# A change to a kernel

A Trainium2 kernel in Tile for eight cores. Each change is traced through the code before it is run; then its result is given, and at the end why.

## The inputs

From the reference program:

~~~python
kernel_name = 'mk_adaln_d1_jaxref_r4_0a29e5'
_drawn_inputs = setup_float32
def setup_float32(seed: int=0):
    np.random.seed(seed)
    _w = jnp.asarray
    def _L0_attn_setup():
        import jax, jax.numpy as jnp
        import numpy as np
        B, C, L = (64, 128, 1024)
        key = jax.random.key(0)
        x = jax.random.normal(key, (B, C, L), dtype=jnp.float32)
        return {'x': x}
    _L0_attn_in = _L0_attn_setup()
    def _L0_ffn_setup():
        import jax, jax.numpy as jnp
        import numpy as np
        D_MODEL = 1024
        D_FF = 2752
        key = jax.random.key(0)
        k1, k2, k3, k4 = jax.random.split(key, 4)
        x = jax.random.normal(k1, (2, 512, D_MODEL), dtype=jnp.float32)
        W_gate = jax.random.normal(k2, (D_FF, D_MODEL), dtype=jnp.float32) * D_MODEL ** (-0.5)
        W_up = jax.random.normal(k3, (D_FF, D_MODEL), dtype=jnp.float32) * D_MODEL ** (-0.5)
        W_down = jax.random.normal(k4, (D_MODEL, D_FF), dtype=jnp.float32) * D_FF ** (-0.5)
        return {'x': x, 'W_gate': W_gate, 'W_up': W_up, 'W_down': W_down}
    _L0_ffn_in = _L0_ffn_setup()
    _L0_c = _w((lambda *s: np.random.randn(*s).astype(np.float32) * 0.05)(2, 1024))
    _L0_wmod = _w((lambda *s: np.random.randn(*s).astype(np.float32) * 0.05)(1024, 6 * 1024) * 1024 ** (-0.5))
    _d = {'L0_attn_x': _L0_attn_in['x'], 'L0_ffn_W_gate': _L0_ffn_in['W_gate'], 'L0_ffn_W_up': _L0_ffn_in['W_up'], 'L0_ffn_W_down': _L0_ffn_in['W_down'], 'L0_c': _L0_c, 'L0_wmod': _L0_wmod}
    _x0 = _d['L0_attn_x']
    _d['L0_attn_x'] = jax.random.normal(jax.random.fold_in(jax.random.key(0), 1), (2, 2048, 1024), dtype=_x0.dtype)
    del _x0
    return _d
def setup_float32(seed=0):
    import zlib
    import numpy as np
    out = dict(_drawn_inputs(seed))
    spreads = {}
    factors = {}
    for name, (base, spread) in spreads.items():
        noise = np.random.default_rng([zlib.crc32(name.encode()), seed]).standard_normal(out[name].shape)
        drawn = base * np.exp(spread * noise) if base else spread * noise
        out[name] = jnp.asarray(drawn.astype(out[name].dtype))
    for name, factor in factors.items():
        out[name] = (out[name] * factor).astype(out[name].dtype)
    return out
def setup_inputs():
    return {k: jnp.asarray(v).astype(jnp.bfloat16) for k, v in setup_float32(0).items()}
~~~

## The kernel

This version passes the check below.

~~~python
import numpy as np
import concourse.bass as bass
import concourse.tile as tile
from concourse import mybir
from concourse.masks import make_identity
from concourse.replica_groups import get_cc_xor_peer_info
ALL = ("core_a", "core_b", "hbm")
BF = mybir.dt.bfloat16
F32 = mybir.dt.float32
ACTF = mybir.ActivationFunctionType
ALU = mybir.AluOpType
GROUPS = [list(range(8))]
NB = 8
NJ = 21
LEFT = 64
CHUNKS = [[0, 1], [2, 3, 4], [5, 6, 7, 8, 9], [10, 11, 12, 13, 14], [15, 16, 17, 18, 19, 20, 21]]
WDCH = [list(range(0, 11)), list(range(11, 22))]
def input_shard_spec():
    return {
        "L0_attn_x": (None, ALL, None),
        "L0_ffn_W_gate": (None, ALL),
        "L0_ffn_W_up": (None, ALL),
        "L0_ffn_W_down": (ALL, None),
    }
def kernel(tc, ins, outs):
    nc = tc.nc
    x_d = ins["L0_attn_x"]
    wg_d = ins["L0_ffn_W_gate"]
    wu_d = ins["L0_ffn_W_up"]
    wd_d = ins["L0_ffn_W_down"]
    c_d = ins["L0_c"]
    wm_d = ins["L0_wmod"]
    out = outs[0]
    sel_d = nc.inline_tensor(np.kron(np.eye(2), np.tile(np.eye(5), (8, 1))).astype(np.float32), name="sel_tab")
    hl_d = nc.inline_tensor(np.kron(np.eye(8), np.tile(np.eye(2), (2, 1))).astype(np.float32), name="hl_tab")
    big = tc.tile_pool(name="big", bufs=1)
    per = tc.tile_pool(name="per", bufs=1)
    wrk = tc.tile_pool(name="wrk", bufs=3)
    with big as big, per as per, wrk as wrk, tc.tile_pool(name="drp", bufs=1, space=bass.MemoryType.DRAM) as drp:
        A0 = 0
        B0 = 45056
        C0 = B0 + 47104
        D0 = C0 + 22528
        E0 = D0 + 5120
        F0 = E0 + 8192
        H20 = F0 + 11008
        X10 = H20 + 8192
        XK0 = X10 + 8192
        def tl(pool, shape, dt, name, **k):
            return pool.tile(shape, dt, name=name, **k)
        ch_cols = [sum(256 if j < NJ else 128 for j in ch) for ch in CHUNKS]
        ch_off = [A0, A0 + 8192, A0 + 20480, B0, B0 + 20480]
        st_off = [0, 1024, 2560, 5120, 7680]
        V, SC, GP, PE = nc.vector, nc.scalar, nc.gpsimd, nc.tensor
        SC.preload_act_table_set("natural_log_exp_and_others")
        xs = tl(big, [128, 4, 1024], BF, "xs", offset=B0)
        for i in (0, 2, 1, 3):
            (nc.sync if i < 2 else SC).dma_start(xs[:, i, :], x_d[i // 2, (i % 2) * 128:(i % 2 + 1) * 128, :])
        pid = nc.sync.partition_id()
        c_sb = tl(per, [16, 128], BF, "c_sb")
        SC.dma_start(c_sb[:], c_d[:, :].rearrange("b (k p) -> (b k) p", p=128))
        sel = tl(per, [80, 10], F32, "sel")
        hl = tl(per, [32, 16], F32, "hl")
        selb = tl(per, [80, 10], BF, "selb")
        SC.dma_start(sel[:], sel_d[:, :])
        SC.dma_start(hl[:], hl_d[:, :])
        wm = [tl(big, [128, 8, 384], BF, f"wm{h}", offset=B0 + 8192 + 6144 * h) for h in range(2)]
        def load_wm(h):
            for u in range(2):
                nc.sync.dma_start(
                    wm[h][:, 4 * u:4 * u + 4, :],
                    wm_d[512 * u:512 * (u + 1), bass.ds(pid * 384 + 3072 * h, 384)].rearrange("(k p) c -> p k c", p=128))
        NE = 5
        wgu_e = [tl(big, [128, NE * 128], BF, f"w_e{u}", offset=D0 + 2560 * u) for u in range(2)]
        LN = NJ - 2 * NE
        LR = NJ - NE
        w_c1 = [tl(big, [128, NE * 4, 32], BF, f"w_c1{u}", offset=B0 + 20480 + 1280 * u) for u in range(2)]
        w_lt = [tl(big, [128, LN * 4, 32], BF, f"w_lt{u}", offset=B0 + 23040 + 2816 * u) for u in range(2)]
        w_lf = [tl(big, [128, 2, 32], BF, f"w_lf{u}", offset=B0 + 28672 + 128 * u) for u in range(2)]
        wd_e = tl(big, [128, 4, NE * 32], BF, "wd_e", offset=C0 + 12288)
        wd_r = tl(big, [128, 4, LR * 32], BF, "wd_r", offset=C0 + 12288 + 1280)
        wd_lf = tl(big, [128, 4, 32], BF, "wd_lf", offset=C0 + 12288 + 5376)
        def load_early(j0, j1):
            for w_sb, w_d in zip(wgu_e, (wg_d, wu_d)):
                v = w_d[0:NE * 128, :].rearrange("(p j) d -> p j d", j=NE)
                nc.sync.dma_start(w_sb[:, j0 * 128:j1 * 128].rearrange("p (j d) -> p j d", d=128), v[:, j0:j1, :])
        def load_squares(w_sb, w_d, j0, j1):
            v = w_d[NE * 128:NJ * 128, :].rearrange("(h r) d -> h r d", h=32)
            for i in range(4):
                nc.sync.dma_start(w_sb[32 * i:32 * i + 32], v[:, 4 * (j0 - NE):4 * (j1 - NE), 32 * i:32 * i + 32])
        def load_late():
            for w_sb, w_d in zip(w_c1, (wg_d, wu_d)):
                load_squares(w_sb, w_d, NE, 2 * NE)
            for w_sb, w_f, w_d in zip(w_lt, w_lf, (wg_d, wu_d)):
                load_squares(w_sb, w_d, 2 * NE, NJ)
                v = w_d[NJ * 128:2752, :].rearrange("(n h) d -> h n d", h=32)
                for i in range(4):
                    nc.sync.dma_start(w_f[32 * i:32 * i + 32], v[:, :, 32 * i:32 * i + 32])
            for i in range(4):
                for w_sb, o, n in ((wd_e, 0, NE * 32), (wd_r, NE * 128, LR * 32)):
                    nc.sync.dma_start(w_sb[32 * i:32 * i + 32], wd_d[:, o + n * i:o + n * (i + 1)].rearrange("(q a) f -> a q f", a=32))
            for i in range(4):
                nc.sync.dma_start(wd_lf[32 * i:32 * i + 32],
                                  wd_d[:, 2688 + 32 * (i % 2):2720 + 32 * (i % 2)].rearrange("(q a) f -> a q f", a=32))
        load_wm(0)
        load_early(0, NE)
        load_wm(1)
        ident = tl(per, [128, 128], BF, "ident")
        make_identity(nc, ident[:])
        oh = tl(per, [128, 64], BF, "oh")
        V.memset(oh[:], 0.0)
        V.memset(oh[:, 31:32], 1.0)
        ones = tl(per, [128, 128], BF, "ones")
        V.memset(ones[:], 1.0 / 1024.0)
        cst = tl(per, [128, 4, 128], BF, "cst")
        V.memset(cst[:], 0.0)
        for g in range(4):
            V.memset(cst[32 * g:32 * g + 32, g, :], 1.0 / 32.0)
        cse = tl(per, [128, 4, 128], BF, "cse")
        GP.memset(cse[:], 0.0)
        msk = tl(per, [128, 2], F32, "msk")
        for g in range(4):
            q = slice(32 * g, 32 * g + 32)
            GP.tensor_copy(cse[q, g, :].rearrange("p (r c) -> p r c", c=32),
                           ident[q, 32 * g:32 * g + 32].rearrange("p (r c) -> p r c", r=1).to_broadcast([32, 4, 32]))
            GP.tensor_scalar(msk[q, 0:1], ident[q, 32 * g + g // 2:32 * g + g // 2 + 1], -1.0, None, op0=ALU.mult)
            GP.tensor_copy(msk[q, 1:2], ident[q, 32 * g + 2 + g // 2:32 * g + 3 + g // 2])
        epst = tl(per, [128, 1], F32, "epst")
        V.memset(epst[:], 1e-5)
        stage = [tl(big, [128, ch_cols[i]], BF, f"stage{i}", offset=F0 + st_off[i]) for i in range(5)]
        stage_d = [tl(per, [128, 11, 128], BF, f"stage_d{i}") for i in range(2)]
        x1T = tl(big, [128, NB, 512], BF, "x1T", offset=X10)
        h2 = tl(big, [128, NB, 512], BF, "h2", offset=H20)
        strow = tl(big, [128, 2, 256], BF, "strow", offset=B0 + 36864)
        K1 = tl(per, [128, 3, 8], F32, "K1")
        K23 = tl(per, [128, 2, 3, 8], F32, "K23")
        K2, K3 = K23[:, 0], K23[:, 1]
        T = tl(per, [128, 4, 3, 8], F32, "T")
        K4 = T[:, 3]
        AS = tl(per, [128, 8, 32], BF, "AS")
        GP.memset(AS[:], 0.0)
        GP.memset(K23[:, 0, 2, :], 0.0)
        GP.memset(K23[:, 1, 0, :], 0.0)
        def first_chunk(i, alloc):
            pt = alloc([128, 1024], BF, "ptw")
            for n, (j, u) in enumerate((j, u) for j in CHUNKS[i] for u in range(2)):
                PE.transpose(pt[:, 128 * n:128 * n + 128], wgu_e[u][:, j * 128:(j + 1) * 128], ident[:])
            return lambda ev, a, b: ev(stage[i][:, a:b], pt[:, a:b])
        def turn_w(i, part=None):
            js = [j for j in CHUNKS[i] if j < NJ]
            src = w_c1 if i == 2 else w_lt
            o = js[0] - (NE if i == 2 else 2 * NE)
            dst = stage[i][:, 0:len(js) * 256].rearrange("p (j u h n) -> p j u n h", u=2, n=4, h=32)
            for n in range(*(part or (0, 2 * len(js)))):
                u, q = n // len(js), n % len(js)
                V.transpose(dst[:, q, u], src[u][:, 4 * (o + q):4 * (o + q) + 4, :])
            if len(js) < len(CHUNKS[i]):
                for u in range(2):
                    V.transpose(stage[i][:, len(js) * 256 + 64 * u:len(js) * 256 + 64 * u + 64],
                                w_lf[u][:].rearrange("p n d -> p (n d)"))
        def turn_wd(js):
            for j in js:
                if j < NE:
                    V.transpose(stage_d[j // 11][:, j % 11, :], wd_e[:].rearrange("p q (h j) -> p j q h", j=NE)[:, j])
                elif j < NJ:
                    V.transpose(stage_d[j // 11][:, j % 11, :],
                                wd_r[:].rearrange("p q (h j n) -> p j q h n", h=8, n=4)[:, j - NE])
                else:
                    V.transpose(stage_d[j // 11][:, j % 11, :], wd_lf[:].rearrange("p q h -> p (q h)"))
        wgu = [None] * 5
        def send_chunk(i):
            wgu[i] = tl(big, [128, 8, ch_cols[i]], BF, f"wgu{i}", offset=ch_off[i])
            with tc.collective(replica_groups=GROUPS, shared_outs=[wgu[i][:]], sems=1, stream=f"w{i % 2}") as cc:
                inc = cc.remote_dma_broadcast_einops(wgu[i][:], stage[i][:], remote_sem=cc.sems[0], repeat="R p f -> S p R f")
                cc.wait_inc(cc.sems[0], inc, acquire=[wgu[i][:]])
        psA = tc.tile_pool(name="psA", bufs=1, space=bass.MemoryType.PSUM)
        ET = mybir.EngineType
        sched = tc.manual_schedule(engines={ET.PE, ET.DVE, ET.Activation, ET.Pool})
        sched.__enter__()
        with psA as ps:
            def bank(tag, name, shape=(128, 512), dt=F32):
                return tl(ps, list(shape), dt, name, tag=tag, bufs=1)
            for t in ("x0", "x1", "x2", "x3", "ta", "tb", "ra", "rb"):
                bank(t, f"{t}_first")
            G0 = tl(per, [32, 384], F32, "modG0")
            open0 = tc.collective(replica_groups=GROUPS, shared_outs=[G0[:]], sems=1, stream="mod0")
            cc0 = open0.__enter__()
            z = tl(big, [128, 4, 1024], BF, "z", offset=B0 + 20480)
            mv = tl(per, [128, 4, 2], F32, "mv")
            rs = tl(per, [128, 4], F32, "rs")
            junk = tl(big, [128, 1024], BF, "junk", offset=C0 + 20480)
            nm = tl(per, [128, 2], F32, "nm")
            qaa = tl(big, [128, 2, 1024], BF, "qaa", offset=C0)
            qab = tl(big, [128, 2, 1024], BF, "qab", offset=C0 + 4096)
            qbb = tl(big, [128, 2, 1024], BF, "qbb", offset=C0 + 8192)
            st = [tl(per, [128, 2, 6], F32, f"st{i}") for i in range(4)]
            def bn(i, h):
                V.bn_stats(st[i][:, h, :], xs[:, i, 512 * h:512 * (h + 1)])
            def aggr(i):
                V.bn_aggr(mv[:, i, :], st[i][:].rearrange("p a b -> p (a b)"))
            def rstd(i, sc=1.0):
                SC.activation(rs[:, i:i + 1], mv[:, i, 1:2], ACTF.Ln, bias=epst[:], scale=sc)
                SC.activation(rs[:, i:i + 1], rs[:, i:i + 1], ACTF.Exp, scale=-0.5)
            def zap(i):
                V.tensor_scalar(z[:, i, :], xs[:, i, :], mv[:, i, 0:1], rs[:, i:i + 1], op0=ALU.subtract, op1=ALU.mult)
            sp = bank("x0", "sp")
            seen = [0]
            def tsum(q, t, src):
                for g in range(4):
                    PE.matmul(sp[32 * g:32 * g + 32, 0:256], oh[:, 31 - q:63 - q], src[:, t, 256 * g:256 * (g + 1)],
                              start=(seen[0] == 0), stop=(seen[0] == 9), tile_position=(0, 32 * g), skip_group_check=True)
                seen[0] += 1
            cT = tl(per, [128, 16], F32, "cT")
            th = tl(per, [128, 16], F32, "th")
            scT = tl(per, [128, 2, 16], BF, "scT")
            warm = bank("ta", "warm")
            for _ in range(8):
                PE.matmul(warm[:, 0:128], ident[:], ident[:], start=True, stop=True)
            ps_c = bank("tb", "ps_c", [128, 16], BF)
            PE.transpose(ps_c[:], c_sb[:], ident[0:16, 0:16])
            bn(0, 0)
            bn(0, 1)
            aggr(0)
            SC.activation(junk[:], xs[:, 2, :], ACTF.Copy, accum_out=nm[:, 0:1])
            SC.activation(nm[:, 1:2], nm[:, 0:1], ACTF.Copy, scale=-1.0 / 1024.0)
            rstd(0)
            bn(1, 0)
            GP.tensor_scalar(mv[:, 2, 0:1], nm[:, 0:1], 1.0 / 1024.0, None, op0=ALU.mult)
            SC.activation(th[:], ps_c[:], ACTF.Exp, scale=-1.0)
            SC.activation(junk[:], xs[:, 2, :], ACTF.Square, bias=nm[:, 1:2], accum_out=mv[:, 2, 1:2])
            bn(1, 1)
            aggr(1)
            zap(0)
            V.tensor_copy(cT[:], ps_c[:])
            GP.tensor_scalar(th[:], th[:], 1.0, None, op0=ALU.add)
            V.reciprocal(th[:], th[:])
            bn(3, 0)
            GP.tensor_tensor(th[:], th[:], cT[:], op=ALU.mult)
            GP.tensor_copy(scT[:, 0, :], th[:])
            GP.tensor_tensor(scT[:, 1, :], th[:], scT[:, 0, :], op=ALU.subtract)
            rstd(2, 1.0 / 1024.0)
            rstd(1)
            zap(2)
            GP.tensor_tensor(qbb[:, 0, :], z[:, 2, :], z[:, 2, :], op=ALU.mult)
            bn(3, 1)
            aggr(3)
            zap(1)
            SC.activation(qaa[:, 0, :], z[:, 0, :], ACTF.Square)
            rstd(3)
            V.tensor_tensor(qab[:, 0, :], z[:, 0, :], z[:, 2, :], op=ALU.mult)
            zap(3)
            V.tensor_tensor(qab[:, 1, :], z[:, 1, :], z[:, 3, :], op=ALU.mult)
            SA, CA, GA = range(3)
            scv = scT[:].rearrange("p u (b k) -> p (u b) k", k=8)
            small = bank("ra", "small")
            def mod_rows(h, copy):
                pm = small[:, 96 * h:96 * h + 96]
                for k in range(8):
                    for g in range(4):
                        PE.matmul(pm[32 * g:32 * g + 4, 0:96], scv[:, :, k], wm[h][:, k, 96 * g:96 * (g + 1)], start=(k == 0), stop=(k == 7),
                                  tile_position=(0, 32 * g), skip_group_check=True)
                row = tl(per, [4, 384], (F32, BF)[h], f"modrow{h}")
                parts = [lambda g=g, copy=copy: (copy or V.tensor_copy)(row[:, 96 * g:96 * g + 96], pm[32 * g:32 * g + 4, 0:96]) for g in range(4)]
                if copy is None:
                    return row, parts
                for f in parts:
                    f()
                return row
            def mod_send(h, row):
                if h == 0:
                    inc = cc0.remote_dma_broadcast_einops(G0[:], row[:], remote_sem=cc0.sems[0], repeat="R b f -> S (R b) f")
                    cc0.wait_inc(cc0.sems[0], inc, acquire=[G0[:]])
                    open0.__exit__(None, None, None)
                    return G0
                G = tl(per, [32, 384], BF, f"modG{h}")
                with tc.collective(replica_groups=GROUPS, shared_outs=[G[:]], sems=1, stream=f"mod{h}") as cc:
                    inc = cc.remote_dma_broadcast_einops(G[:], row[:], remote_sem=cc.sems[0], repeat="R b f -> S (R b) f")
                    cc.wait_inc(cc.sems[0], inc, acquire=[G[:]])
                return G
            hlb = tl(per, [32, 16], BF, "hlb")
            def mod_mm(h, G):
                pc = (small if h else bank("tb", "pc0"))[:, 192:240].rearrange("p (j c) -> p j c", j=3)
                for j in range(3):
                    PE.matmul(pc[:, j, :], G[:, j * 128:(j + 1) * 128], (hl, hlb)[h][:], start=True, stop=True)
                return pc
            def mod_take(h, pc, now=True):
                m = tl(per, [128, 2, 3, 8], F32, f"mod{h}")
                parts = [lambda b=b: V.tensor_copy(
                    m[:, b].rearrange("p c k -> p (c k)").rearrange("p (r j) -> p r j", j=3),
                    pc.rearrange("p j (r b) -> p b r j", b=2)[:, b]) for b in range(2)]
                if not now:
                    return m, parts
                for f in parts:
                    f()
                return m
            za, zb = z[:, 0:2, :], z[:, 2:4, :]
            ptz = {}
            def z_tr(blk, tag):
                pt = bank(tag, "ptz", [128, 2, 512], BF)
                for u in range(2):
                    for i in range(4):
                        PE.transpose(pt[:, u, i * 128:(i + 1) * 128], z[:, i, (blk + u) * 128:(blk + u + 1) * 128], ident[:])
                ptz[blk] = pt
            NP = 4
            xb = [None] * NB
            def base_x(k):
                xb[k] = bank(("x3", "x0", "x1", "x2", "tb", "ra", "ta", "rb")[k], f"xb{k}")
                for i in range(4):
                    PE.matmul(xb[k][:, i * 128:(i + 1) * 128], xs[:, i, k * 128:(k + 1) * 128], ident[:], start=(i == 0), stop=False,
                              skip_group_check=True)
            for _ in range(14):
                PE.matmul(warm[:, 0:128], ident[:], ident[:], start=True, stop=True)
            base_x(0)
            base_x(7)
            QAA, QAB, QBB, QZA, QZB = range(5)
            tsum(QZA, 0, za)
            tsum(QZB, 0, zb)
            mod_send(0, mod_rows(0, SC.copy))
            SC.activation(qaa[:, 1, :], z[:, 1, :], ACTF.Square)
            SC.activation(qbb[:, 1, 512:1024], z[:, 3, 512:1024], ACTF.Square)
            V.tensor_tensor(qbb[:, 1, 0:512], z[:, 3, 0:512], z[:, 3, 0:512], op=ALU.mult)
            tsum(QAA, 0, qaa)
            tsum(QZA, 1, za)
            ev0, ev1 = [first_chunk(i, lambda sh, dt, nm: bank(f"x{i + 1}", nm, sh, dt)) for i in range(2)]
            tsum(QAB, 0, qab)
            tsum(QBB, 0, qbb)
            tsum(QZB, 1, zb)
            z_tr(6, "ta")
            tsum(QAA, 1, qaa)
            tsum(QAB, 1, qab)
            tsum(QBB, 1, qbb)
            ev0(V.tensor_copy, 0, ch_cols[0])
            ev1(V.tensor_copy, 0, ch_cols[1])
            V.tensor_copy(selb[:], sel[:])
            GP.tensor_copy(hlb[:], hl[:])
            SC.copy(strow[:, 0, :], sp[:, 0:256])
            pc0 = mod_mm(0, G0)
            row1, rp = mod_rows(1, None)
            V.tensor_tensor(strow[:, 1, :], sp[:, 0:256], strow[:, 0, :], op=ALU.subtract)
            stG = [tl(big, [80, 512], BF, f"stG{x}", offset=E0 + 1024 * x) for x in range(2)]
            with tc.collective(replica_groups=GROUPS, shared_outs=[q[:] for q in stG], sems=1, stream="stat") as cc:
                inc = 0
                for g in range(4):
                    inc += cc.remote_dma_broadcast_einops(
                        stG[g // 2][40 * (g % 2):40 * (g % 2) + 40, :], strow[32 * g:32 * g + 5].rearrange("p u f -> p (u f)"),
                        remote_sem=cc.sems[0], repeat="R q f -> S (R q) f")
                cc.wait_inc(cc.sems[0], inc, acquire=[q[:] for q in stG])
            def clamp(eng, dst, src, shape, fill=()):
                m = tl(wrk, shape, F32, "cl_m", tag="cl_m")
                s = tl(wrk, shape, F32, "cl_s", tag="cl_s")
                fill = iter(fill)
                eng.scalar_tensor_tensor(m[:], src, -1.0, src, op0=ALU.mult, op1=ALU.max)
                next(fill, lambda: None)()
                eng.tensor_scalar(m[:], m[:], 0.25, None, op0=ALU.max)
                eng.tensor_scalar(s[:], src, 0.0, 2.0, op0=ALU.is_ge, op1=ALU.mult)
                next(fill, lambda: None)()
                eng.scalar_tensor_tensor(dst, s[:], -1.0, m[:], op0=ALU.add, op1=ALU.mult)
                next(fill, lambda: None)()
            dg = tl(big, [128, 2, NB, 128], BF, "dg", offset=B0 + 8192)
            def base_g(k):
                for b in range(2):
                    PE.matmul(xb[k][:, 256 * b:256 * (b + 1)], dg[:, b, k, :], hT[:, k, 256 * b:256 * (b + 1)], start=False,
                              stop=(k >= 3), skip_group_check=True)
            mod = mod_take(0, pc0)
            z_tr(0, "tb")
            z_tr(2, "x1")
            z_tr(4, "x2")
            base_x(1)
            A1 = tl(per, [128, 2, 8], F32, "A1")
            V.tensor_scalar(A1[:], mod[:, :, CA, :], 1.0, None, op0=ALU.add)
            g1 = tl(per, [128, 2, 8], F32, "g1")
            gg = tl(per, [128, 2, 8], F32, "gg")
            clamp(V, g1[:], mod[:, :, GA, :], [128, 2, 8], rp[:3])
            V.tensor_scalar(gg[:], g1[:], 2.0, None, op0=ALU.mult)
            rp[3]()
            Aa, Ab, sa_, sb_ = A1[:, 0, :], A1[:, 1, :], mod[:, 0, SA, :], mod[:, 1, SA, :]
            GP.tensor_tensor(K1[:, 0, :], Aa, Aa, op=ALU.mult)
            GP.tensor_tensor(K1[:, 1, :], Aa, Ab, op=ALU.mult)
            GP.tensor_tensor(K1[:, 2, :], Ab, Ab, op=ALU.mult)
            GP.tensor_tensor(K2[:, 1, :], Aa, sb_, op=ALU.mult)
            GP.tensor_tensor(K3[:, 1, :], Ab, sa_, op=ALU.mult)
            hT = tl(big, [128, NB, 512], BF, "hT", offset=B0 + 28672)
            Dt = tl(big, [128, NB, 256], BF, "Dt", offset=C0 + 12288)
            def h_half(blk, u, eng=SC, bs=(0, 1)):
                pt, k = ptz[blk], blk + u
                for b in bs:
                    hs = slice(256 * b, 256 * b + 256)
                    if eng is SC:
                        SC.activation(hT[:, k, hs], pt[:, u, hs], ACTF.Identity, bias=mod[:, b, SA, k:k + 1], scale=A1[:, b, k:k + 1])
                    else:
                        V.tensor_scalar(hT[:, k, hs], pt[:, u, hs], A1[:, b, k:k + 1], mod[:, b, SA, k:k + 1],
                                        op0=ALU.mult, op1=ALU.add)
            def h_blocks(blk, eng):
                for u in range(2):
                    h_half(blk, u, eng)
            def dmake(k):
                V.tensor_tensor(Dt[:, k, :], hT[:, k, 256:512], hT[:, k, 0:256], op=ALU.subtract)
            def dgmake(eng, k):
                eng.tensor_tensor(dg[:, :, k, :], ident[:].rearrange("p (b c) -> p b c", b=1).to_broadcast([128, 2, 128]),
                                  gg[:, :, k:k + 1].to_broadcast([128, 2, 128]), op=ALU.mult)
            V.scalar_tensor_tensor(K2[:, 0, :], Aa, 2.0, sa_, op0=ALU.mult, op1=ALU.mult)
            V.scalar_tensor_tensor(K3[:, 2, :], Ab, 2.0, sb_, op0=ALU.mult, op1=ALU.mult)
            V.scalar_tensor_tensor(K4[:, 0, :], sa_, 2048.0, sa_, op0=ALU.mult, op1=ALU.mult)
            V.scalar_tensor_tensor(K4[:, 1, :], sa_, 2048.0, sb_, op0=ALU.mult, op1=ALU.mult)
            V.scalar_tensor_tensor(K4[:, 2, :], sb_, 2048.0, sb_, op0=ALU.mult, op1=ALU.mult)
            h_blocks(6, SC)
            h_half(0, 0, V)
            G1 = mod_send(1, row1)
            dgmake(GP, 0)
            send_chunk(0)
            for k in (6, 7, 2, 1):
                dgmake(GP, k)
            def dmake_p(k):
                GP.tensor_tensor(Dt[:, k, :], hT[:, k, 256:512], hT[:, k, 0:256], op=ALU.subtract)
            def dg1(b, k):
                V.tensor_scalar(dg[:, b, k, :], ident[:], gg[:, b, k:k + 1], None, op0=ALU.mult)
            ps_q = small[:, 288:328].rearrange("p (q k) -> p q k", k=8)
            E = tl(per, [128, 2, 2, 8], F32, "E")
            for x in range(2):
                for w in range(2):
                    for u in range(2):
                        PE.matmul(ps_q[:, :, 4 * x + w:4 * x + w + 3:2].rearrange("p q i -> p i q"),
                                  stG[x][:, 256 * u + 128 * w:256 * u + 128 * w + 128], selb[:], start=(u == 0), stop=(u == 1))
            h_half(2, 0)
            h_half(2, 1)
            dmake_p(2)
            for k in (3, 5):
                dgmake(GP, k)
            S3 = tl(per, [128, 3, 8], F32, "S3")
            M = tl(per, [128, 2, 8], F32, "M")
            A2 = tl(per, [128, 2, 8], F32, "A2")
            SB, CB, GB = range(3)
            kap = tl(per, [128, 2, 8], F32, "kap")
            h_half(0, 1, V, (0,))
            V.tensor_tensor(T[:, 0], ps_q[:, 0:3, :], K1[:], op=ALU.mult)
            V.tensor_tensor(T[:, 1:3], K23[:], ps_q[:, 3:5, :].rearrange("p (t r) k -> p t r k", r=1).to_broadcast([128, 2, 3, 8]), op=ALU.mult)
            dg1(0, 4)
            V.tensor_reduce(S3[:].rearrange("p q k -> p (q k)"), T[:].rearrange("p t q k -> p (q k) t"), axis=mybir.AxisListType.X, op=ALU.add)
            dg1(1, 4)
            V.tensor_tensor(M[:], S3[:, 0:2, :], S3[:, 1:3, :], op=ALU.max)
            V.tensor_tensor(E[:, 0], S3[:, 0:2, :], M[:], op=ALU.subtract)
            V.tensor_tensor(E[:, 1], S3[:, 1:3, :], M[:], op=ALU.subtract)
            h_half(0, 1, V, (1,))
            SC.activation(E[:], E[:], ACTF.Exp, scale=float(2048.0 ** -0.5))
            h_blocks(4, SC)
            for k in (4, 5, 6, 7):
                dmake_p(k)
            send_chunk(1)
            base_x(6)
            base_g(0)
            base_g(6)
            pc1 = mod_mm(1, G1)
            base_g(7)
            base_x(2)
            base_g(2)
            base_x(4)
            base_g(1)
            base_g(4)
            V.tensor_tensor(M[:], E[:, 0], E[:, 1], op=ALU.add)
            dmake(0)
            V.reciprocal(M[:], M[:])
            dmake(1)
            V.tensor_tensor(M[:], M[:], g1[:], op=ALU.mult)
            mod2, takes = mod_take(1, pc1, False)
            takes[0]()
            V.tensor_tensor(kap[:, 0, :], E[:, 1, 0, :], M[:, 0, :], op=ALU.mult)
            V.scalar_tensor_tensor(kap[:, 1, :], E[:, 0, 1, :], -1.0, M[:, 1, :], op0=ALU.mult, op1=ALU.mult)
            takes[1]()
            dk = tl(big, [128, 2, 6, 128], BF, "dk", offset=C0)
            def dkmake(k):
                for b in range(2):
                    V.tensor_scalar(dk[:, b, k, :], ident[:], kap[:, b, k:k + 1], None, op0=ALU.mult)
            def kapply(k):
                for b in range(2):
                    PE.matmul(xb[k][:, 256 * b:256 * (b + 1)], dk[:, b, k, :], Dt[:, k, :], start=False, stop=True,
                              skip_group_check=True)
                SC.copy(x1T[:, k, :], xb[k][:])
            def stt(k):
                for b in range(2):
                    V.scalar_tensor_tensor(x1T[:, k, 256 * b:256 * (b + 1)], Dt[:, k, :], kap[:, b, k:k + 1],
                                           xb[k][:, 256 * b:256 * (b + 1)], op0=ALU.mult, op1=ALU.add)
            sqs = {k: tl(big, [128, 512], BF, f"sq{k}", offset=C0 + 4096 + 1024 * k) for k in range(8)}
            def square(eng, k):
                if eng is SC:
                    SC.activation(sqs[k][:], x1T[:, k, :], ACTF.Square)
                else:
                    eng.tensor_tensor(sqs[k][:], x1T[:, k, :], x1T[:, k, :], op=ALU.mult)
            sumn = [0]
            def sums(w, k):
                src = (x1T[:, k, :], sqs[k][:])[w]
                for g in range(4):
                    PE.matmul(ps_s[w][32 * g:32 * g + 32, 0:128], ones[:, 0:32], src[:, 128 * g:128 * g + 128],
                              start=(sumn[0] % NB == 0), stop=(sumn[0] % NB == NB - 1), tile_position=(0, 32 * g), skip_group_check=True)
                sumn[0] += 1
            a2x = tl(big, [128, NB, 512], BF, "a2x", offset=B0 + 37888)
            def scale(k, eng=V, bs=(0, 1)):
                for b in bs:
                    hs = slice(256 * b, 256 * b + 256)
                    if eng is SC:
                        SC.activation(a2x[:, k, hs], x1T[:, k, hs], ACTF.Copy, scale=A2[:, b, k:k + 1])
                    else:
                        V.tensor_scalar(a2x[:, k, hs], x1T[:, k, hs], A2[:, b, k:k + 1], None, op0=ALU.mult)
            korder = [0, 1, 2, 3, 6, 4, 5, 7]
            def raw(k):
                for g in range(4):
                    PE.matmul(pr[g][:], wgu[0][:, k, 128 * g:128 * (g + 1)], a2x[:, k, :], start=(k == korder[0]), stop=False,
                              skip_group_check=True)
            base_x(5)
            dkmake(0)
            kapply(0)
            dkmake(1)
            kapply(1)
            base_x(3)
            base_g(3)
            square(GP, 0)
            V.tensor_scalar(A2[:], mod2[:, :, CB, :], 1.0, None, op0=ALU.add)
            dkmake(2)
            kapply(2)
            square(GP, 1)
            dmake(3)
            V.tensor_copy(AS[:, :, 0:2].rearrange("p k b -> p b k"), A2[:])
            V.tensor_copy(AS[:, :, 2:4].rearrange("p k b -> p b k"), mod2[:, :, SB, :])
            base_g(5)
            scale(0)
            pr = [bank(f"x{(g + 3) % 4}", f"pr{g}") for g in range(4)]
            stt(3)
            scale(1, SC, (1,))
            scale(2, SC)
            square(SC, 2)
            raw(0)
            scale(1, V, (0,))
            stt(5)
            raw(1)
            square(SC, 3)
            stt(4)
            scale(3)
            stt(6)
            stt(7)
            scale(5, SC)
            square(SC, 4)
            square(SC, 5)
            square(SC, 6)
            ps_s = [bank("ra", "ps_m"), bank("tb", "ps_s")]
            raw(2)
            square(V, 7)
            raw(3)
            for w in range(2):
                for k in (0, 1, 2, 3, 4, 5, 6, 7):
                    sums(w, k)
            pas = bank("ta", "pas", (128, 128))
            for k in range(NB):
                for g in range(4):
                    PE.matmul(pas[32 * g:32 * g + 32, :], AS[:, k, :], wgu[0][:, k, 128 * g:128 * (g + 1)],
                              start=(k == 0), stop=(k == NB - 1), tile_position=(0, 32 * g), skip_group_check=True)
            scale(6)
            load_late()
            mean = tl(big, [128, 512], BF, "mean", offset=C0 + 18432)
            rst = tl(big, [128, 512], BF, "rst", offset=C0 + 19456)
            Rm = tl(big, [128, 512], BF, "Rm", offset=C0 + 20480)
            msq = tl(per, [128, 128], F32, "msq")
            sgm = tl(per, [128, 128], F32, "sgm")
            r0 = tl(per, [128, 128], F32, "r0")
            sml = tl(per, [128, 3, 128], BF, "sml")
            def spread(alloc, nm_, table, i):
                pb = alloc(nm_)
                for g in range(4):
                    PE.matmul(pb[:, 128 * g:128 * g + 128], table[:, g, :], sml[:, i, :],
                              start=(g == 0), stop=(g == 3), skip_group_check=True)
                return pb
            def xm(k, eng=V):
                eng.tensor_tensor(h2[:, k, :], x1T[:, k, :], mean[:], op=ALU.subtract)
            SC.activation(msq[:], ps_s[0][:, 0:128], ACTF.Square)
            V.tensor_copy(sml[:, 0, :], ps_s[0][:, 0:128])
            V.tensor_scalar(r0[:], ps_s[0][:, 0:128], msk[:, 0:1], None, op0=ALU.mult)
            V.tensor_tensor(msq[:], ps_s[1][:, 0:128], msq[:], op=ALU.subtract)
            scale(4)
            scale(7)
            turn_w(2, (0, 5))
            SC.activation(msq[:], msq[:], ACTF.Ln, bias=epst[:])
            SC.activation(sml[:, 1, :], msq[:], ACTF.Exp, scale=-0.5)
            SC.activation(sgm[:], msq[:], ACTF.Exp, scale=0.5)
            pb0 = spread(lambda n: bank("rb", n), "ps_b0", cst, 0)
            SC.copy(mean[:], pb0[:])
            asb = tl(per, [128, 128], BF, "asb")
            SC.copy(asb[:], pas[:])
            raw(6)
            V.scalar_tensor_tensor(sml[:, 2, :], sgm[:], msk[:, 1:2], r0[:], op0=ALU.mult, op1=ALU.add)
            for k in (5, 6, 7):
                xm(k, GP)
            xm(0)
            xm(1)
            pb1 = spread(lambda n: bank("ra", n), "ps_b1", cst, 1)
            SC.copy(rst[:], pb1[:])
            raw(4)
            pbr = spread(lambda n: bank("tb", n), "ps_br", cse, 2)
            SC.copy(Rm[:], pbr[:])
            raw(5)
            raw(7)
            for g in range(4):
                PE.matmul(pr[g][:], asb[32 * g:32 * g + 32, :], Rm[32 * g:32 * g + 32, :], start=False, stop=True,
                          tile_position=(32 * g, 0), skip_group_check=True)
            g2 = tl(per, [128, 32], F32, "g2")
            g2r = tl(per, [128, 32], F32, "g2r")
            V.memset(g2[:, 16:32], 0.0)
            gbd = drp.tile([2, 1024], F32, name="gbd")
            def aff(k):
                eng = GP if k in (2, 4, 6) else V
                eng.tensor_scalar(h2[:, k, 0:256], h2[:, k, 0:256], A2[:, 0, k:k + 1], mod2[:, 0, SB, k:k + 1], op0=ALU.mult, op1=ALU.add)
            def mul(k):
                V.tensor_tensor(h2[:, k, :], h2[:, k, :], rst[:], op=ALU.mult)
                SC.activation(h2[:, k, 256:512], h2[:, k, 256:512], ACTF.Identity, bias=mod2[:, 1, SB, k:k + 1], scale=A2[:, 1, k:k + 1])
            def turn(n):
                turn_w(2, (n, n + 1))
            for f, k in ((mul, 0), (turn, 5), (aff, 0), (xm, 2), (mul, 1), (turn, 6), (aff, 1), (xm, 3), (mul, 2), (aff, 2), (xm, 4),
                         (mul, 3), (turn, 7), (aff, 3), (mul, 4), (aff, 4), (turn, 8), (mul, 5), (mul, 6), (aff, 5), (aff, 6), (mul, 7),
                         (turn, 9), (aff, 7)):
                f(k)
            send_chunk(2)
            actvs = [tl(big, [128, 12, 512], BF, "actv0", offset=C0), tl(big, [128, 10, 512], BF, "actv1", offset=C0 + 12288)]
            def actv(j):
                return actvs[0][:, j, :] if j < 12 else actvs[1][:, j - 12, :]
            for j in range(2):
                tg = tl(wrk, [128, 512], F32, "tg", tag="tg", bufs=2)
                V.tensor_tensor(tg[:], pr[2 * j][:], rst[:], op=ALU.mult)
                sg = tl(wrk, [128, 512], BF, "sg", tag="t512", bufs=5)
                SC.activation(sg[:], tg[:], ACTF.Silu)
                tu = tl(wrk, [128, 512], F32, "tg", tag="tg", bufs=2)
                V.tensor_tensor(tu[:], pr[2 * j + 1][:], rst[:], op=ALU.mult)
                V.tensor_tensor(actv(j), tu[:], sg[:], op=ALU.mult)
        psB = tc.tile_pool(name="psB", bufs=1, space=bass.MemoryType.PSUM, reuse_waits="tile")
        with psB as ps:
            nmm = [0]
            tags = [("mc", 2), ("mc", 2), ("mb", 2), ("mb", 2)] + [("ma", 4)] * 4
            for tg_, bf_ in (("ma", 4), ("mb", 2), ("mc", 2)):
                tl(ps, [128, 512], F32, f"{tg_}_first", tag=tg_, bufs=bf_)
            def mmt(name, shape=(128, 512), dt=F32):
                tag, bufs = tags[nmm[0] % 8]
                nmm[0] += 1
                return tl(ps, list(shape), dt, name, tag=tag, bufs=bufs)
            x1k = tl(big, [128, 4, 1024], BF, "x1k", offset=XK0)
            y = tl(big, [128, 4, 4, NB, 32], BF, "y", offset=B0 + 37888)
            def residual(k):
                V.transpose(y[:, :, :, k, :].rearrange("p n t d -> p t n d"), x1T[:, k, :])
            def residual_move():
                for i in range(4):
                    for n in range(4):
                        nc.sync.dma_start(
                            x1k[32 * n:32 * n + 32].rearrange("p t (k i d) -> p (t k) i d", i=4, d=32)[:, :, i, :],
                            y[32 * i:32 * i + 32, n].rearrange("p t k d -> p (t k) d"))
            def wcol(j):
                for i, ch in enumerate(CHUNKS):
                    if j in ch:
                        return wgu[i], (j - ch[0]) * 256
            gb = tl(big, [128, 2, 1024], F32, "gb", offset=E0)
            def gate_rows():
                V.transpose(g2r[:], g2[:])
                for i in range(4):
                    nc.sync.dma_start(gbd[:].rearrange("b (k i p) -> (b k) i p", i=4, p=32)[:, i, :], g2r[32 * i:32 * i + 16, :])
                for b in range(2):
                    nc.sync.dma_start(gb[:, b, :], gbd[b:b + 1, :].to_broadcast([128, 1024]))
            extra = {4: [lambda k=k: residual(k) for k in range(4)], 5: [*[lambda k=k: residual(k) for k in range(4, 8)], residual_move],
                     3: [lambda: turn_w(3), lambda: send_chunk(3)],
                     7: [lambda: turn_w(4), lambda: send_chunk(4)],
                     8: [lambda: turn_wd(range(0, 6))], 9: [lambda: turn_wd(range(6, 11))],
                     10: [lambda: turn_wd(range(11, 17))], 11: [lambda: turn_wd(range(17, 22))],
                     12: [lambda: clamp(V, g2[:, 0:16].rearrange("p (b k) -> p b k", b=2), mod2[:, :, GB, :], [128, 2, 8])], 13: [gate_rows]}
            groups = [[j] for j in range(2, NJ)]
            def leftover():
                wt, o = wcol(21)
                pl = mmt("pl")
                for r in range(NB):
                    PE.matmul(pl[:], wt[:, r, o:o + 128], h2[:, r, :], start=(r == 0), stop=(r == 7))
                sg = tl(wrk, [128, 512], BF, "sg", tag="t512", bufs=5)
                up = tl(wrk, [64, 512], BF, "up", tag="up", bufs=1)
                SC.activation(sg[0:64, :], pl[0:64, :], ACTF.Silu)
                SC.copy(up[:], pl[64:128, :])
                V.tensor_tensor(actv(21)[0:64], up[:], sg[0:64, :], op=ALU.mult)
                SC.copy(actv(21)[64:128], actv(21)[0:64])
            for grp in groups:
                if grp[0] == NJ - 1:
                    leftover()
                pg = {}
                for j in grp:
                    pg[j] = (mmt("pg"), mmt("pu"))
                for r in range(NB):
                    for j in grp:
                        wt, o = wcol(j)
                        PE.matmul(pg[j][0][:], wt[:, r, o:o + 128], h2[:, r, :], start=(r == 0), stop=(r == 7))
                        PE.matmul(pg[j][1][:], wt[:, r, o + 128:o + 256], h2[:, r, :], start=(r == 0), stop=(r == 7))
                for j in grp:
                    sg = tl(wrk, [128, 512], BF, "sg", tag="t512", bufs=5)
                    SC.activation(sg[:], pg[j][0][:], ACTF.Silu)
                    V.tensor_tensor(actv(j), pg[j][1][:], sg[:], op=ALU.mult)
                for f in extra.get(grp[-1], ()):
                    f()
            wd = [tl(big, [128, 8, 11, 128], BF, f"wd{i}", offset=A0 + 22528 * i) for i in range(2)]
            with tc.collective(replica_groups=GROUPS, shared_outs=[wd[0][:], wd[1][:]], sems=2, stream="wd") as cc:
                incs = []
                for i in range(2):
                    incs.append(cc.remote_dma_broadcast_einops(
                        wd[i][:].rearrange("p r a b -> p r (a b)"), stage_d[i][:].rearrange("p a b -> p (a b)"),
                        remote_sem=cc.sems[i], repeat="R p f -> S p R f"))
                for i in range(2):
                    cc.wait_inc(cc.sems[i], incs[i], acquire=[wd[i][:]])
            pieces = [(t, 0, 128, h * 512, 512) for t in range(3) for h in range(2)] + [(3, 0, 128, 0, 256), (3, 96, 32, 768, 256)]
            pieces += [(3, 0, 128, 256, 256), (3, 0, 64, 512, 256), (3, 64, 64, 512, 256), (3, 0, 64, 768, 256), (3, 64, 32, 768, 256)]
            rec_off = [B0 + 8192 * i for i in range(5)] + [F0, H20, X10 + 4096, H20 + 4096, X10, X10, X10 + 4096, X10 + 4096]
            recs = {}
            for i, (_, _, _, _, w) in enumerate(pieces):
                if rec_off[i] not in recs:
                    recs[rec_off[i]] = tl(big, [128, 8, w], BF, f"rec{i}", offset=rec_off[i])
            def rec(i, r0, r1):
                return recs[rec_off[i]][pieces[i][1]:pieces[i][1] + pieces[i][2], r0:r1, :]
            def wcols(j, p, d0_, w):
                if w >= 128:
                    return wd[j // 11][p, d0_ // 128:(d0_ + w) // 128, j % 11, :]
                return wd[j // 11][p, d0_ // 128, j % 11, d0_ % 128:d0_ % 128 + w]
            pos = {}
            def col_groups(i):
                t, t0, nt, d0_, w = pieces[i]
                n = w * nt // 128
                return [(slice(nt * g, nt * g + nt), d0_ + n * g, n) for g in range(128 // nt)]
            def product(i, j, k0, k1, start, stop):
                t, t0, nt, d0_, w = pieces[i]
                for g, (q, c, n) in enumerate(col_groups(i)):
                    PE.matmul(pos[i][q, 0:n], actv(j)[k0:k1, t * 128 + t0:t * 128 + t0 + nt], wcols(j, slice(k0, k1), c, n),
                              start=start, stop=stop, tile_position=(k0, nt * g), skip_group_check=True)
            def leftovers(ids):
                for i in ids:
                    pos[i] = mmt("po")
                for i in ids:
                    product(i, 21, 64 * (i % 2), 64 * (i % 2) + 64, True, False)
            gbx, x1x = {}, {}
            for i, (t, t0, nt, d0_, w) in enumerate(pieces):
                if nt == 128:
                    continue
                n = w * nt // 128
                x1x[i] = tl(per, [128, n], BF, f"x1x{i}")
                new = (nt, d0_) not in gbx
                if new:
                    gbx[nt, d0_] = tl(per, [128, n], F32, f"gbx{i}")
                for q, c, n in col_groups(i):
                    nc.sync.dma_start(x1x[i][q, :], x1k[t0:t0 + nt, t, c:c + n])
                    if new:
                        nc.sync.dma_start(gbx[nt, d0_][q, :], gbd[t // 2:t // 2 + 1, c:c + n].to_broadcast([nt, n]))
            leftovers(range(6))
            for i, (t, t0, nt, d0_, w) in enumerate(pieces):
                if i == 5:
                    leftovers(range(6, 10))
                if i == 7:
                    leftovers(range(10, len(pieces)))
                b = t // 2
                for j in range(NJ):
                    product(i, j, 0, 128, False, j == NJ - 1)
                tmp = tl(wrk, [128, 512], BF, "tmp", tag="t512", bufs=5)
                if nt == 128:
                    V.tensor_tensor(tmp[:, 0:w], pos[i][:, 0:w], gb[:, b, d0_:d0_ + w], op=ALU.mult)
                    V.tensor_tensor(rec(i, 0, 1)[:, 0, :], tmp[:, 0:w], x1k[:, t, d0_:d0_ + w], op=ALU.add)
                    continue
                n = w * nt // 128
                V.tensor_tensor(tmp[:, 0:n], pos[i][:, 0:n], gbx[nt, d0_][:], op=ALU.mult)
                for q, c, n in col_groups(i):
                    V.tensor_tensor(rec(i, 0, 1)[:, 0, c - d0_:c - d0_ + n], tmp[q, 0:n], x1x[i][q, :], op=ALU.add)
            sched.__exit__(None, None, None)
            outs_ = [recs[o][:, 1:8, :] for o in recs]
            with tc.collective(replica_groups=GROUPS, shared_outs=outs_, sems=len(pieces) - 2, stream="out") as cc:
                for arm in tc.SwitchCoreId(engines=[ET.Pool, ET.SP], n=128):
                    rank = arm.logical % 8
                    chip = arm.logical - rank
                    if rank:
                        peer = get_cc_xor_peer_info(arm.logical, rank)
                        for i in range(len(pieces)):
                            cc.remote_dma(rec(i, rank, rank + 1)[:, 0, :], rec(i, 0, 1)[:, 0, :], remote_sem=cc.sems[max(i - 2, 0)],
                                          pid=peer.peer_pid, routing_id=peer.peer_routing_id, dma_engine_mask=peer.peer_dma_mask)
                    else:
                        cc.wait_entry_barrier(synchronizes=[])
                        inc = sum(get_cc_xor_peer_info(chip + q, q).peer_dma_mask.bit_count() for q in range(1, 8))
                        for i, (t, t0, nt, d0_, w) in enumerate(pieces):
                            ov = out[t // 2].rearrange("(r t p) d -> t p r d", r=8, t=2)[t % 2][t0:t0 + nt, :, d0_:d0_ + w]
                            if i == 0:
                                cc.wait_inc(cc.sems[0], 3 * inc, acquire=[rec(k, 1, 8) for k in range(3)])
                            elif i > 2:
                                cc.wait_inc(cc.sems[i - 2], inc, acquire=[rec(i, 1, 8)])
                            nc.sync.dma_start(ov, rec(i, 0, 8))
~~~

## The check

Each version is built for the chip and then run in the instruction-level simulator with its race detector on. The run must end, and the outputs must be finite and agree with the reference within bounds. A version can fail by a data race, a semaphore race, a deadlock, NaN or inf, wrong values, a read of memory that it has not written, or a refusal by the build. The simulator fills memory that was never written with NaN and refuses most reads of bytes that still belong to an earlier tile. Tile gives a tile its slot at its first write; tiles of one tag take their slots in the order in which the code first writes them, while other ready work may be reordered; a deadlock over slots is found when the kernel is built.

## Change 1, to the kernel above

~~~diff
--- before.py
+++ after.py
@@ -727,9 +727,9 @@
                               start=start, stop=stop, tile_position=(k0, nt * g), skip_group_check=True)
             def leftovers(ids):
                 for i in ids:
-                    pos[i] = mmt("po")
-                for i in ids:
-                    product(i, 21, 64 * (i % 2), 64 * (i % 2) + 64, True, False)
+                    pos[i] = pos[7][:, 64:128] if i == 12 else mmt("po")
+                for m, i in enumerate(ids):
+                    product(i, 21, 64 * (m % 2), 64 * (m % 2) + 64, i != 12, False)
             gbx, x1x = {}, {}
             for i, (t, t0, nt, d0_, w) in enumerate(pieces):
                 if nt == 128:
@@ -746,9 +746,7 @@
             leftovers(range(6))
             for i, (t, t0, nt, d0_, w) in enumerate(pieces):
                 if i == 5:
-                    leftovers(range(6, 10))
-                if i == 7:
-                    leftovers(range(10, len(pieces)))
+                    leftovers((6, 8, 9, 10, 11, 7, 12))
                 b = t // 2
                 for j in range(NJ):
                     product(i, j, 0, 128, False, j == NJ - 1)
~~~

### Trace

1. Hunk 1, in `leftovers`: piece 12 no longer takes its own `mmt("po")` bank. `pos[12]` becomes columns 64:128 of piece 7's bank. The contraction half now follows the position m in the list instead of i, and piece 12's leftover matmuls get `start=False`. Hunk 2: the calls at i == 5 and i == 7 become one call at i == 5, in the order 6, 8, 9, 10, 11, 7, 12. Tags "ma", "mb" and "mc" are touched; no semaphore is.

2. Shapes. Pieces 7 and 12 are `(3, 96, 32, 768, 256)` and `(3, 64, 32, 768, 256)`, so nt = 32, n = 64 and there are four column groups. Piece 7 writes columns 0:64 in each quadrant. Piece 12 writes `pos[12][q, 0:64]`, bank columns 64:128. The byte ranges are disjoint in one 2 KiB bank. In the list 7 precedes 12, so `pos[7]` exists when it is sliced.

3. Do the slots still cycle? Phase B takes 38 tiles for j = 2..20 and one `pl`, so piece 0 is number 39. Pieces 0..5 get ma, mc, mc, mb, mb, ma. The new call gives 6, 8, 9 → ma; 10, 11 → mc; 7 → mb. Over ma's four slots, piece 9 reuses piece 0's. Pieces 10 and 11 reuse those of 1 and 2, and 7 reuses that of 3. Pieces 0..4 have their products and evacuations written before the i == 5 call, and piece 5 keeps its own bank. No wait points forward, so no cycle arises.

4. Does `start=False` on piece 12 read stale data? Piece 7's leftover starts with True in each group g, and each group is one quadrant. By the Trainium skill's PSUM page that clears the bits of the whole bank in that quadrant. Only columns 0:64 are set again. Piece 12's first write therefore finds clear bits in 64:128 and overwrites. All later products of both pieces pass start False, so neither clears the other. The values accumulate correctly if the writes land.

5. Are the operands there? m gives 6→rows 0, 8→64, 9→0, 10→64, 11→0, 7→64, 12→0. `actv(21)[64:128]` is a copy of the lower half, and `wd_lf` loads the 64 leftover rows twice by `i % 2`. Either half gives the same product.

6. Which array tiles do 7 and 12 use? `tile_position=(k0, nt * g)`: piece 7 runs at (64, 0), (64, 32), (64, 64), (64, 96) and piece 12 immediately after at (0, 0), (0, 32), (0, 64), (0, 96), each with K = 64. These are different row tiles, and for equal g they target the same bank and quadrant. Does anything separate them? All eight matmuls sit on one queue, no product lies between the two pieces, and each reads operands already available. The skill's TensorE page has matmuls in distinct row groups running concurrently, started about 4 ns apart. Queue order thus starts them in turn without holding the second row tile back.

7. Could Tile insert the missing order? Two TensorE instructions get queue order only, and writes from different row tiles into one bank are exactly the case it leaves unprotected. The skill's PSUM page says different row tiles may not access one bank at the same time; disjoint columns do not help, and the outcome is a collision error or lost sums. In the earlier code `mmt("po")` gave 7 and 12 separate banks, so the alternation of halves never met one bank.

8. Does the same fault occur elsewhere? 6, 8, 9, 10 and 11 each have their own bank. The later `product(i, j, 0, 128, ...)` uses all rows, so it overlaps either half's row groups and cannot run beside them. The `asb` matmuls use row tile 32g, but each goes to its own `pr[g]`.

9. Evacuation: the VectorE read of `pos[7][:, 0:64]` precedes piece 12's full products. Both belong to one PSUM tile, so the same-bank tracking between two engines orders them. Piece 7's leftover and piece 12's leftover both precede that read. That part is sound.

10. Weighing: slots, written bits and operands hold. What remains is piece 7's leftover at row 64 next to piece 12's at row 0, in one bank and the same quadrants, with nothing ordering them. It is met at the i == 5 call, before any output. The forecast is a PSUM bank conflict between two TensorE writes; the residual doubt is whether the detector counts row tiles of one engine.

Verdict before the run: it fails with a data race (chance of passing: 24 in 100).

### Result

The version failed with a data race.

~~~text
concourse.bass_interp.WorkerRaceCondition: Worker process crashed during simulation: 1 (exit code 1), 2 (exit code 1), 3 (exit code 1), 4 (exit code 1), 5 (exit code 1), 6 (exit code 1), 7 (exit code 1), 8 (exit code 1)
Worker 1 raised bass_rust.PsumBankConflict: PSUM bank conflict (core 0): PE WRITE(po_1679) and the earlier PE WRITE(po_1679) both use PSUM bank 4, partitions 0-31, and nothing orders them: the earlier instruction is PE instruction #1623 and engine PE is only synchronized with PE instructions through #1563. PSUM collision: two Tensor Engine matmuls from different row tiles (stationary operands at SBUF partitions 64 and 0, tiling mode 64x32) write the same PSUM bank quadrant (partitions 0-31 and 0-31) without ordering. The PE array runs different row tiles of one tiling mode concurrently; on trn [cut]
Prior Instruction I-1688 :  PE Matmult wait:S[DVE_88]>=226 out=[dt.float32@po_1679_set:[[512, 32], [1, 64]]] in=[dt.bfloat16@wd1_1494_set+730624:[[11264, 64], [1, 64]], dt.bfloat16@actv1_961_set+332768:[[5120, 64], [1, 32]]] start_tensor_calc=True stop_tensor_calc=False tile_size=(64, 32) tile_position=(64, 0) ldweights=False  layer=timed_kernel
Current Instruction I-1692 :  PE Matmult out=[dt.float32@po_1679_set+64:[[512, 32], [1, 64]]] in=[dt.bfloat16@wd1_1494_set+9728:[[11264, 64], [1, 64]], dt.bfloat16@actv1_961_set+5056:[[5120, 64], [1, 32]]] start_tensor_calc=False stop_tensor_calc=False tile_size=(64, 32) tile_position=(0, 0) ldweights=False  layer=timed_kernel
Prior Instruction Traceback:
File "kernel.py", line 749, in kernel
leftovers((6, 8, 9, 10, 11, 7, 12))
File "kernel.py", line 732, in leftovers
product(i, 21, 64 * (m % 2), 64 * (m % 2) + 64, i != 12, False)
File "kernel.py", line 726, in product
PE.matmul(pos[i][q, 0:n], actv(j)[k0:k1, t * 128 + 
~~~

## Trying a fix

Steps 6 and 7 found this fault. The prior I-1688 is piece 7's leftover at (64, 0), the current I-1692 piece 12's at (0, 0), both on po_1679 in bank 4, partitions 0-31. Piece 12 needs piece 7's row half.

~~~diff
--- before.py
+++ after.py
@@ -730,5 +730,6 @@
                     pos[i] = pos[7][:, 64:128] if i == 12 else mmt("po")
                 for m, i in enumerate(ids):
-                    product(i, 21, 64 * (m % 2), 64 * (m % 2) + 64, i != 12, False)
+                    h = 64 * (min(m, 5) % 2)
+                    product(i, 21, h, h + 64, i != 12, False)
             gbx, x1x = {}, {}
             for i, (t, t0, nt, d0_, w) in enumerate(pieces):
~~~

Piece 12 now runs at row 64 like piece 7, so one row tile writes that bank and queue order suffices. Positions 0 to 5 keep their halves, and rows 64:128 of both operands repeat the lower ones. No tile or count changes. Overwriting columns 64:128 by clear bits is what `spread` already relies on. The remaining risk is the later sharing, piece 7's evacuation before piece 12's full products, which Tile should order. Chance of passing: 88 in 100.

The patched version passed the check.

The run confirms that the row half was the fault and that the sharing of piece 7's bank passes; the patched version was not run on a chip. The patch cures the fault and adds no wait. It gives up only the alternation of halves between pieces 7 and 12, so these two no longer use different row tiles. A separate `mmt("po")` for piece 12, with its leftover matmuls at start True again, would also mend it, but would take back the shared bank.

## Why change 1 failed

The deciding rule is on the Trainium skill's PSUM page: matmuls from different row tiles of one tiling mode may not write one bank and quadrant unordered, whichever columns they use. Before the change, a separate `mmt("po")` bank per piece protected the alternation of halves.

A run on a chip would be expected to go wrong too: the page measured error 1004 at four or more fp32 columns per matmul, and these have 64. This kernel on a chip was not run.

The trace in hindsight. The forecast of a failure was right. Steps 6 and 7 decided it, and they hold. The recount of slots agrees: 19 groups of two tiles plus `pl` make 39, so, counting from zero, piece 0 has index 39, tag ma, and piece 7 takes index 50, tag mb. The message settles the doubt in step 10, since it reports two PE writes from different row tiles. It names g = 0 only; the same clash for the other three quadrants follows from the code. The patched version passed with the slots and the `start=False` of piece 12 unchanged, which agrees with steps 3 and 4.

To carry over. When two accumulations with K below 128 are packed into one PSUM bank, work out the row tile of every matmul. Where those of one tiling mode write the same quadrant, keep them on one row tile or order them. Disjoint columns and correct written bits do not protect neighbouring matmuls from different row tiles in the same quadrant.
